# A change to a kernel

A Trainium2 kernel in Tile. Each change is traced through the code before it is run; then its result is given, and at the end why.

## The inputs

From the reference program:

~~~python
kernel_name = 'mk_gnn_resnorm_d4_gnn_r32_0a8a3d'
~~~

The reference program's inputs, by name, type and shape:

~~~text
x: float32 [3125, 256]
src: int32 [50000]
dst: int32 [50000]
edge_attr_10: float32 [50000, 10]
edge_attr_4: float32 [50000, 4]
L0_gnn_w_in: float32 [256, 256]
L0_gnn_b_in: float32 [256]
L0_gnn_ln1_g: float32 [2, 256]
L0_gnn_ln1_b: float32 [2, 256]
L0_gnn_ln2_g: float32 [2, 256]
L0_gnn_ln2_b: float32 [2, 256]
L0_gnn_wq: float32 [2, 256, 256]
L0_gnn_bq: float32 [2, 256]
L0_gnn_wk: float32 [2, 256, 256]
L0_gnn_bk: float32 [2, 256]
L0_gnn_wv: float32 [2, 256, 256]
L0_gnn_bv: float32 [2, 256]
L0_gnn_wo: float32 [2, 256, 256]
L0_gnn_bo: float32 [2, 256]
L0_gnn_w1: float32 [2, 256, 1024]
L0_gnn_b1: float32 [2, 1024]
L0_gnn_w2: float32 [2, 1024, 256]
L0_gnn_b2: float32 [2, 256]
L1_gnn_W: float32 [256, 64]
L1_gnn_Wl: float32 [4, 64]
L1_gnn_Wr: float32 [4, 64]
L1_gnn_b: float32 [64]
L2_gnn_W1: float32 [256, 256]
L2_gnn_b1: float32 [256]
L2_gnn_W2: float32 [256, 256]
L2_gnn_b2: float32 [256]
L2_gnn_a: float32 [1]
L3_gnn_w_00_0: float32 [64, 64]
L3_gnn_w_11_0: float32 [64, 64]
L3_gnn_w_01_1: float32 [64, 64]
L3_gnn_w_10_1: float32 [64, 64]
L3_gnn_fc_w1: float32 [10, 64]
L3_gnn_fc_w2: float32 [64, 1]
~~~

## The kernel

This version passes the check below. Parts that the changes do not touch are left out, as marked.

~~~python
import math
from contextlib import ExitStack
import concourse.bass as bass
import concourse.tile as tile
from concourse import mybir
from concourse.masks import make_identity
F32 = mybir.dt.float32
I32 = mybir.dt.int32
I16 = mybir.dt.int16
BF16 = mybir.dt.bfloat16
AF = mybir.ActivationFunctionType
ALU = mybir.AluOpType
AX = mybir.AxisListType
PSUM = bass.MemoryType.PSUM
DRAM = bass.MemoryType.DRAM
P = 128
D = 256
N = 3125
NN = 25
NP = NN * P
E = 50000
NT = 391
EP = NT * P
G = 5
NC = 16
TC = 25
CE = TC * P
H = 8
DH = D // H
FF = 1024
LAYERS = 2
H1, D1 = 4, 64
# ... lines 33 to 37 left out
NHI, NLO = NP // 64, 64
# ... lines 39 to 41 left out
CAP = S * P
SL = 8
W = 40
ER = 408
EL = ER * P
# ... lines 47 to 54 left out
RS = 1280
FILL = 4, 5
FILLED = 60, 220, NT
PARTS = ((0, 6), (6, 6), (12, 5))
PARTS_L = PARTS[0], (6, 2)
GP = 3
class Order:
    pass
class General:
    def __init__(self, ctx, tc, a, shared):
# ... lines 65 to 67 left out
        self.dram = ctx.enter_context(tc.tile_pool(name="dram", bufs=1, space=DRAM))
# ... lines 69 to 148 left out
            ones = cp.tile([NHI, NLO], F32, name="ones")
# ... lines 150 to 189 left out
            before = cp.tile([P, NT], F32, name="before")
# ... lines 191 to 236 left out
        group = "scatter_" + tag
# ... lines 238 to 247 left out
        o.rows = k.tile([P, NT, width], F32, name="rows_" + tag)
# ... lines 249 to 291 left out
    def sums_table(self, tag, width, fill=None):
# ... lines 293 to 301 left out
    def edge_sums(self, o, table, width, load, mult, extra=None):
        nc, tc = self.nc, self.tc
        to = table[:EP, :].rearrange("(p j) f -> p j f", p=P)
        with tc.tile_pool(name="es", bufs=2) as sp, \
                tc.tile_pool(name="esk", bufs=2, space=PSUM) as pk, \
                tc.tile_pool(name="eso", bufs=3, space=PSUM) as po:
# ... lines 308 to 319 left out
                    acc = po.tile([P, 512], F32, name="acc")
# ... lines 321 to 339 left out
        acc = psum.tile([P, width], F32, name="carry")
# ... lines 341 to 346 left out
        rows = self.dram.tile([NC * TC, P], F32, name="key_rows")
# ... lines 348 to 479 left out
    def attention_block(self, l, h, s_self, tables, o, key_rows):
        nc, tc, a = self.nc, self.tc, self.a
        q_tab, k_tab, v_tab = tables
        scale = 1.0 / math.sqrt(DH)
        W = D + H
        sums = self.sums_table(f"att{l}", W + H, (W, -BIG))
        with ExitStack() as at:
            ep = at.enter_context(tc.tile_pool(name="att2", bufs=1))
# ... lines 488 to 528 left out
        with ExitStack() as at:
# ... lines 530 to 534 left out
            b1 = cp.tile([P, FF // P], F32, name="b1f")
# ... lines 536 to 541 left out
            with tc.tile_pool(name="agg1", bufs=1) as gp, tc.tile_pool(name="agg", bufs=2) as sp, \
# ... lines 543 to 556 left out
                rz = gp.tile([P, NN, H], F32, name="rz")
# ... lines 558 to 580 left out
            with tc.tile_pool(name="ffn", bufs=2) as sp, \
                    tc.tile_pool(name="ffnp", bufs=2, space=PSUM) as pp:
                for t0, n in NODE_GROUPS:
# ... lines 584 to 594 left out
                    hid = sp.tile([P, FF // P, 4 * P], F32, name="hid")
# ... lines 596 to 622 left out
    def layer0(self, h, s_self, tables, o):
        nc, tc = self.nc, self.tc
        key_rows = self.chunk_keys(o)
        for l in range(LAYERS):
            if l:
                tables, _ = self.qkv(l, h, s_self)
# ... lines 629 to 642 left out
    def layer1(self, o):
        nc, tc, a = self.nc, self.tc, self.a
        W = D + H1
# ... lines 646 to 648 left out
        with tc.tile_pool(name="l1w", bufs=1) as cp, tc.tile_pool(name="l1s", bufs=2) as sp, \
# ... lines 650 to 654 left out
            for t in range(NN):
# ... lines 656 to 661 left out
                y_p = pp.tile([P, D1 + 2 * H1], F32, name="y_p")
# ... lines 663 to 691 left out
        with tc.tile_pool(name="l1n1", bufs=1) as cp, tc.tile_pool(name="l1n", bufs=2) as sp, \
# ... lines 693 to 697 left out
            bf = b.rearrange("p h d -> p (h d)")
            mv = cp.tile([P, NN, 2], F32, name="mv_x")
            for t in range(NN):
                res = sp.tile([P, W], F32, name="res1")
                self.node_sums(o, sums, last, t, res, W, sp, pp)
                rz = sp.tile([P, H1], F32, name="rz1")
                nc.vector.tensor_scalar(rz, res[:, D:], 1e-12, None, op0=ALU.max)
                nc.vector.reciprocal(rz, rz)
                y = sp.tile([P, D], F32, name="y1")
# ... lines 707 to 710 left out
                neg = sp.tile([P, D], F32, name="neg")
# ... lines 712 to 732 left out
    def prelu(self, out, y, slope, sp):
        nc = self.nc
        neg = sp.tile([P, D], F32, name="neg2")
        nc.vector.tensor_scalar(neg, y, 0.0, slope, op0=ALU.min, op1=ALU.mult)
        nc.vector.scalar_tensor_tensor(out, y, 0.0, neg, op0=ALU.max, op1=ALU.add)
    def layer2(self, by_src, by_dst):
        nc, tc, a = self.nc, self.tc, self.a
        with tc.tile_pool(name="l2", bufs=1) as lp:
# ... lines 741 to 743 left out
            for n in (1, 2):
# ... lines 745 to 747 left out
                with tc.tile_pool(name="l2w", bufs=1) as cp, tc.tile_pool(name="l2s", bufs=2) as sp, \
                        tc.tile_pool(name="l2p", bufs=2, space=PSUM) as pp:
                    w = self.weight(cp, a[f"L2_gnn_W{n}"], "l2_W")
                    for t in range(NN):
                        xt = self.transposed(pp, sp, src[:, t, :], "xt3")
                        y_p = pp.tile([P, D], F32, name="y2_p")
# ... lines 754 to 785 left out
    def layer3(self, o, out):
        nc, tc, a = self.nc, self.tc, self.a
        M = 64
# ... lines 789 to 791 left out
        with tc.tile_pool(name="l3w", bufs=1) as cp, tc.tile_pool(name="l3s", bufs=2) as sp, \
# ... lines 793 to 802 left out
            for t in range(NN):
# ... lines 804 to 809 left out
                y_p = pp.tile([P, 2, 4, M], F32, name="y3_p")
# ... lines 811 to 848 left out
    def run(self, out):
# ... lines 850 to 852 left out
        with tc.tile_pool(name="h", bufs=1) as hp:
            h = hp.tile([P, NN, D], F32, name="h")
            s_self = hp.tile([P, NN, H], F32, name="s_self")
            with tc.tile_pool(name="ed", bufs=1) as ep:
# ... lines 857 to 874 left out
                tables, scores = self.qkv(0, h, s_self)
# ... lines 876 to 898 left out
class Sorted(General):
# ... lines 900 to 946 left out
        for n, rows, dt in (("d", self.dst_rows, I16), ("s", self.src_rows, I32)):
# ... lines 948 to 952 left out
    def counts(self, k, cp, sp, raw):
# ... lines 954 to 956 left out
        self.put0 = k.tile([P, NT], I32, name="put0")
# ... lines 958 to 965 left out
        nc.vector.scalar_tensor_tensor(code, d, float(NP), src, op0=ALU.mult, op1=ALU.add)
        more = cp.tile([P, NT], BF16, name="more")
        seen = cp.tile([P, NT], BF16, name="seen")
# ... lines 969 to 984 left out
        nc.vector.tensor_scalar(away, seen, 0.0, None, op0=ALU.is_gt)
        pad = cp.tile([P, NT], F32, name="pad")
        nc.vector.tensor_scalar(pad, d, float(NP), None, op0=ALU.is_ge)
        nc.vector.tensor_max(away, away, pad)
        behind = cp.tile([P, NT], F32, name="behind")
        nc.gpsimd.iota(behind, pattern=[[1, NT]], base=NP * NP, channel_multiplier=NT,
                       allow_small_or_imprecise_dtypes=True)
# ... lines 992 to 995 left out
    def clear(self, z, c):
        rows = self.mat[:NP * NP, :].rearrange("(p c) o -> p (c o)", p=P)
# ... lines 998 to 1000 left out
    def zeros(self):
        z = self.keep.tile([P, ZB], BF16, name="zmat")
        self.nc.vector.memset(z, 0.0)
        self.mat = self.dram.tile([NP * NP + EP, 1], BF16, name="mat")
        return z
    def fill(self, put, j, behind=None):
        tc = self.tc
        with tc.issue_after(behind.ins) if behind else ExitStack():
            ins = tc.nc.gpsimd.indirect_dma_start(
                out=self.mat, out_offset=bass.IndirectOffsetOnAxis(ap=put, axis=0),
                in_=self.count[:, j:j + 1], in_offset=None)
        tc.declare_no_dep(ins.ins, group="fill", reason="each place is written once")
        tc.add_to_no_dep_group("fill", ins.ins)
    def load_weights(self, l):
# ... lines 1015 to 1021 left out
        w.b1 = cp.tile([P, FF // P], F32, name="b1f")
# ... lines 1023 to 1039 left out
    def load_qkv(self, l, cp):
# ... lines 1041 to 1055 left out
        def fold(pp):
            rows = cp.tile([P, D // P, P], F32, name="ln_rows")
# ... lines 1058 to 1067 left out
    def layernorm(self, sp, out, src, gain=None, bias=None):
        nc = self.nc
        mv = sp.tile([P, 2], F32, name="mv")
        self.stats(sp, src, mv)
        r = sp.tile([P, 1], F32, name="rstd")
        nc.scalar.activation(r, mv[:, 1:2], AF.Sqrt, bias=self.eps)
        nc.vector.reciprocal(r, r)
        nc.vector.tensor_scalar(out, src, mv[:, 0:1], r, op0=ALU.subtract, op1=ALU.mult)
        if gain is not None:
            nc.vector.tensor_mul(out, out, gain)
            nc.vector.tensor_add(out, out, bias)
    def normalized(self, sp, out, src):
# ... lines 1080 to 1087 left out
        nc.scalar.activation(out, src, AF.Identity, scale=r, bias=m)
    def qkv_tile(self, w, t, h, sp, pp, mp):
        xn = sp.tile([P, D], F32, name="xn")
        self.normalized(sp, xn, h)
        self.qkv_rows(w, t, xn, sp, pp, mp)
    def qkv_rows(self, w, t, xn, sp, pp, mp):
# ... lines 1094 to 1096 left out
        for c0, n in ((0, 2 * D), (2 * D, D)):
            y_p = mp.tile([P, 2 * D], F32, name="mm")
            for k in range(D // P):
                nc.tensor.matmul(y_p[:, :n], xt[:, k, :], w.w[:, k, c0:c0 + n], start=(k == 0), stop=(k == 1))
            nc.vector.tensor_add(y[:, c0:c0 + n], y_p[:, :n], w.b[:, c0:c0 + n])
        nc.sync.dma_start(w.kv[t * P:(t + 1) * P, :], y[:, D:])
        q = sp.tile([P, 3, D], BF16, name="q3")
        self.split(sp, q, y[:, :D])
# ... lines 1105 to 1115 left out
    def project_all(self, w, xs, wi, b, z, sp, ip, pp, mp, beside):
        nc = self.nc
        last = None
        for t in range(NN):
# ... lines 1120 to 1126 left out
            for c in range(2 * t, min(2 * t + 2, NP * NP // P // ZC)):
# ... lines 1128 to 1130 left out
            if last is not None:
                self.qkv_rows(w, t - 1, last, sp, pp, mp)
# ... lines 1133 to 1135 left out
            next(beside, None)
        self.qkv_rows(w, NN - 1, last, sp, pp, mp)
        for t in range(NN - LATE, NN):
            self.edges_of(t)
    def scales(self, sp, mv, n):
        nc = self.nc
        r = sp.tile([P, GP], F32, name="rstd")
        nc.scalar.activation(r[:, :n], mv[:, :n, 1], AF.Sqrt, bias=self.eps)
        yield
        nc.vector.reciprocal(r[:, :n], r[:, :n])
# ... lines 1146 to 1148 left out
    def feed(self, hs, tiles, w, nxt, sp, hp, tp, mp):
        nc, n = self.nc, len(tiles)
        K = range(D // P)
        def turned(out, src):
            t = tp.tile([P, D // P, P], F32, name="xt_p")
            for k in K:
                nc.tensor.transpose(t[:, k, :], src[:, k * P:(k + 1) * P], self.ident)
            nc.scalar.copy(out, t)
# ... lines 1157 to 1159 left out
        r, m = yield from self.scales(sp, mv, n)
        xn = hp.tile([P, GP, D], F32, name="xn3")
        for i in range(n):
            nc.scalar.activation(xn[:, i, :], hs[:, i, :], AF.Identity, scale=r[:, i:i + 1], bias=m[:, i:i + 1])
        yield
        xt = hp.tile([P, D // P, GP, P], F32, name="xt2")
        for i in range(n):
            turned(xt[:, :, i, :], xn[:, i, :])
            yield
        hid = hp.tile([P, FF // P, GP * P], F32, name="hid")
        for f in range(FF // P):
            y_p = mp.tile([P, 2 * D], F32, name="mm")
# ... lines 1172 to 1178 stand in the diff
            x0 = hp.tile([P, GP, D], F32, name="xn3")
            for i, u in enumerate(tiles):
                nc.sync.dma_start(x0[:, i, :], self.a["x"][u * P:(u + 1) * P, :])
        for i, u in enumerate(tiles):
            h = hs[:, i, :]
            nc.vector.tensor_add(h, h, w.b2)
            y_p = mp.tile([P, 2 * D], F32, name="mm")
            for f in range(FF // P):
                nc.tensor.matmul(y_p[:, :D], hid[:, f, i * P:(i + 1) * P], w.w2[:, f, :],
# ... lines 1188 to 1194 stand in the diff
                nc.sync.dma_start(self.h[u * P:(u + 1) * P, :], h)
            self.stats(sp, h, mv[:, i, :])
            yield
        r, m = yield from self.scales(sp, mv, n)
        xn = hp.tile([P, GP, D], F32, name="xn3")
        for i, u in enumerate(tiles):
            nc.scalar.activation(xn[:, i, :], hs[:, i, :], AF.Identity, scale=r[:, i:i + 1], bias=m[:, i:i + 1])
            if nxt is None:
                nc.sync.dma_start(self.h[u * P:(u + 1) * P, :], xn[:, i, :])
        yield
        if nxt is None:
            l1 = self.l1
            for i, u in enumerate(tiles):
                xt = sp.tile([P, D // P, P], F32, name="xt")
                turned(xt, xn[:, i, :])
                yield
                y_p = mp.tile([P, 2 * D], F32, name="mm")
                for k in K:
                    nc.tensor.matmul(y_p[:, :D1 + 2 * H1], xt[:, k, :], l1.w[:, k, :], start=(k == 0), stop=(k == 1))
                yt_p = mp.tile([P, 2 * D], F32, name="mm")
                for k in K:
                    nc.tensor.matmul(yt_p[:D1, :P], l1.w[:, k, :D1], xt[:, k, :], start=(k == 0), stop=(k == 1))
                nc.vector.tensor_copy(l1.xa[:, u, :D1], y_p[:, :D1])
                nc.vector.tensor_copy(l1.er[:, u, :], y_p[:, D1:D1 + 2 * H1])
                yt = sp.tile([D1, P], F32, name="yt")
                nc.scalar.copy(yt, yt_p[:D1, :P])
                nc.sync.dma_start(l1.yt[:, u * P:(u + 1) * P], yt)
                yield
            return
        for i, u in enumerate(tiles):
            xt = sp.tile([P, D // P, P], F32, name="xt")
            turned(xt, xn[:, i, :])
            yield
            y = hp.tile([P, 3 * D], F32, name="qkv")
            for c0, c in ((0, 2 * D), (2 * D, D)):
                y_p = mp.tile([P, 2 * D], F32, name="mm")
                for k in K:
                    nc.tensor.matmul(y_p[:, :c], xt[:, k, :], nxt.w[:, k, c0:c0 + c], start=(k == 0), stop=(k == 1))
                nc.vector.tensor_add(y[:, c0:c0 + c], y_p[:, :c], nxt.b[:, c0:c0 + c])
                if c0 == 0:
                    q = hp.tile([P, 3, D], BF16, name="q3")
                    nc.scalar.copy(q[:, 0, :], y[:, :D])
                yield
# ... lines 1238 to 1240 left out
            nc.scalar.copy(q[:, 1, :], rest)
# ... lines 1242 to 1245 left out
            nc.sync.dma_start(nxt.q[u * P:(u + 1) * P, :], q.rearrange("p a f -> p (a f)"))
            yield
    def attend(self, l, qw):
        tc, a, plain = self.tc, self.a, self.nc
        nc = self.nc = InOrder(tc)
        scale = 1.0 / math.sqrt(DH)
        L, KV = D + H, 2 * D + H
        with ExitStack() as at:
            pool = lambda n, b, **k: at.enter_context(tc.tile_pool(name=n, bufs=b, **k))
            kp, op, ep, sp, hp = pool("kv", 7), pool("ohp", 3), pool("oht", 2), pool("sm", 2), pool("hidp", 1)
# ... lines 1256 to 1267 stand in the diff
                if t < NN and i < len(self.parts_of(t)):
                    s0, n = self.parts_of(t)[i]
                    kv = kp.tile([P, PARTS[0][1], KV], F32, name="kv")
                    for s in range(n):
                        last = self.gather(kv[:, s, :2 * D], qw.kv, self.src[:, t, s0 + s:s0 + s + 1])
                    tiles[t].kv.append(kv)
                    behind_all[0] = last
                    return last
            def start(t):
                if t >= NN:
                    return
                s = tiles[t] = Shared()
# ... lines 1280 to 1282 left out
                s.keys = ep.tile([P, CAP], I16, name="keys", bufs=1)
# ... lines 1284 to 1288 left out
            def members(t):
                if t >= NN:
                    return
                s = tiles[t]
                s.oht = ep.tile([P, CAP], BF16, name="oht")[:, :s.n * P]
# ... lines 1294 to 1297 left out
            def scores(t):
                s = tiles[t]
                s.sc = sp.tile([P, S, H], F32, name="sc")[:, :s.n]
                for i, (h0, hn) in enumerate(self.parts_of(t)):
                    kv = s.kv[i]
                    for s0 in range(0, hn, 2):
                        n = min(2, hn - s0)
                        qe = qp.tile([P, 2, D], F32, name="qe")
                        for u in range(n):
                            for k in range(3):
                                nc.tensor.matmul(qe[:, u, :], s.slots[:, h0 + s0 + u, :], s.q[:, k, :],
                                                 start=(k == 0), stop=(k == 2))
                        nc.vector.tensor_mul(kv[:, s0:s0 + n, :D], kv[:, s0:s0 + n, :D], qe[:, :n, :])
                    nc.vector.tensor_reduce(s.sc[:, h0:h0 + hn, :],
                                            kv[:, :hn, :D].rearrange("p s (h d) -> p s h d", d=DH),
                                            AX.X, ALU.add)
                    if l == 0 and i == 0:
                        before = ep2.tile([P, S, 3 * H], F32, name="te")
                        nc.tensor.matmul(before[:, 0, :1], self.lower, self.deg[:, t:t + 1], start=True, stop=True)
                    if l == 0 and i == 1:
                        nc.vector.tensor_copy(self.row[:, t:t + 1], before[:, 0, :1])
                    pump(1)
                edges = self.scores[t % 2]
                nc.sync.dma_start(edges[:s.n * P, :].rearrange("(p s) h -> p s h", s=s.n), s.sc)
                behind = fetch(t + 1, 0) or behind_all[0]
                for c in range(FILLED[l] + t * FILL[l], FILLED[l] + (t + 1) * FILL[l]):
                    self.fill(self.put0[:, c:c + 1], c, behind)
                s.mine = sp.tile([P, W, H], F32, name="mine")
                behind_all[0] = nc.gpsimd.indirect_dma_start(
                    out=s.mine.rearrange("p w h -> p (w h)"), out_offset=None, in_=edges,
                    in_offset=bass.IndirectOffsetOnAxis(ap=self.row[:, t:t + 1], axis=0))
                s.vt = sp.tile([P, D], F32, name="vt")
                nc.sync.dma_start(s.vt, qw.kv[t * P:(t + 1) * P, D:])
            def maxima(t):
                s = tiles[t]
# ... lines 1333 to 1335 left out
                nc.vector.tensor_add(s.mine, s.mine, pen[:, :, None].to_broadcast([P, W, H]))
# ... lines 1337 to 1352 left out
            def weights(t):
# ... lines 1354 to 1360 left out
                for i, (h0, hn) in enumerate(self.parts_of(t)):
                    oh = op.tile([P, PARTS[0][1], P], F32, name="oh")
                    nc.vector.tensor_tensor(oh[:, :hn], self.iota[:, None, :].to_broadcast([P, hn, P]),
                                            self.key[:, t, h0:h0 + hn, None].to_broadcast([P, hn, P]),
                                            op=ALU.is_equal)
                    s.oh.append(oh)
            def values(t, i):
                s = tiles[t]
                if i >= len(s.kv):
                    return
                h0, hn = self.parts_of(t)[i]
                kv = s.kv[i]
                if i == 0:
                    s.acc = ap.tile([P, L], F32, name="acc")
                v = kv[:, :hn, D:2 * D].rearrange("p s (h d) -> p s h d", d=DH)
                nc.vector.tensor_mul(v, v, kv[:, :hn, 2 * D:, None].to_broadcast([P, hn, H, DH]))
                for u in range(hn):
                    nc.tensor.matmul(s.acc, s.oh[i][:, u, :], kv[:, u, D:], start=(h0 + u == 0), stop=(h0 + u == s.n - 1))
                fetch(t + 2, i + 1) if i + 1 < len(PARTS) else None
            def normal(t):
                s = tiles[t]
                rz = sp.tile([P, H], F32, name="rz")
                nc.vector.tensor_add(rz, s.cs, s.acc[:, D:])
                nc.vector.reciprocal(rz, rz)
                has = sp.tile([P, 1], F32, name="has")
                nc.vector.tensor_scalar(has, self.deg[:, t:t + 1], 0.0, None, op0=ALU.is_gt)
                nc.vector.tensor_scalar(rz, rz, has, None, op0=ALU.mult)
                head = [P, H, DH]
                vh = s.vt.rearrange("p (h d) -> p h d", d=DH)
                nc.vector.tensor_add(s.vt, s.vt, s.acc[:, :D])
                nc.vector.tensor_mul(vh, vh, rz[:, :, None].to_broadcast(head))
            def project(t):
                s = tiles[t]
                y_p = mp.tile([P, 2 * D], F32, name="mm")
                for k in range(D // P):
                    nc.tensor.matmul(y_p[:, :D], s.at[:, k, :], w.wo[:, k, :], start=(k == 0), stop=(k == 1))
                return y_p
            def put(t, y_p):
                s = tiles.pop(t)
                nc.vector.tensor_add(s.h, s.h, w.bo)
                nc.vector.tensor_add(s.h, s.h, y_p[:, :D])
                group.append(t)
                if len(group) == GP or t >= NN - 3:
                    work.append(self.feed(s.hs[:, t % GP + 1 - len(group):], list(group), w, nxt, sp, hp, tp, mp))
                    if t < NN - 2:
                        work.extend(self.radial(sp, mp) for _ in range(2 if t < GP else 1))
                    group.clear()
# ... lines 1408 to 1415 left out
            for t in range(NN + 2):
                p, pp = t - 1, t - 2
                start(t + 1)
                if 0 <= pp < NN:
                    s = tiles[pp]
# ... lines 1421 to 1424 left out
                if t < NN:
                    scores(t)
                    if t == 0:
                        fetch(1, 1)
                        fetch(1, 2)
                        w.fold(mp)
                    if t == 1:
                        nxt.fold(mp) if nxt else self.l1.fold(mp, tp)
                if 0 <= p < NN:
                    maxima(p)
                if 0 <= pp < NN:
                    normal(pp)
                    pump(1)
                    s = tiles[pp]
                    s.at = sp.tile([P, D // P, P], F32, name="xt")
                    t_p = tp.tile([P, D // P, P], F32, name="xt_p")
                    for k in range(D // P):
                        nc.tensor.transpose(t_p[:, k, :], s.vt[:, k * P:(k + 1) * P], self.ident)
                    nc.scalar.copy(s.at, t_p)
                if 0 <= p < NN:
# ... lines 1445 to 1452 stand in the diff
                    if i == 0 and 0 <= pp < NN:
                        put(pp, y_p)
                    pump(2 if l else 3) if t < NN else pump(8)
                if 0 <= p < NN:
                    s = tiles[p]
                    vh = s.vt.rearrange("p (h d) -> p h d", d=DH)
# ... lines 1459 to 1464 stand in the diff
        nc, a = self.nc, self.a
        l1, cp, wp = self.l1, self.k1, self.wp
        l1.w = wp.tile([P, D // P, D1 + 2 * H1], F32, name="l1_w")
        nc.sync.dma_start(l1.w[:, :, :D1], a["L1_gnn_W"].rearrange("(k p) f -> p k f", p=P))
        l1.wr = cp.tile([D1, 2 * H1], F32, name="l1_wr")
        nc.sync.dma_start(l1.wr[:, :H1], a["L1_gnn_Wr"])
        nc.sync.dma_start(l1.wr[:, H1:], a["L1_gnn_Wl"])
        nc.vector.memset(l1.xa[:, :, D1:], 1.0)
        def fold(mp, tp):
            t = tp.tile([P, D // P, P], F32, name="xt_p")
            for k in range(D // P):
                nc.tensor.transpose(t[:D1, k, :], l1.w[:, k, :D1], self.ident)
            wt = wp.tile([D1, D // P, P], F32, name="l1_wt")
            nc.vector.tensor_copy(wt, t[:D1])
            p = mp.tile([P, 2 * D], F32, name="mm")
# ... lines 1480 to 1483 left out
    def layer0(self, qw):
        nc = self.nc
        self.scores = []
        z = self.wp.tile([P, H], F32, name="zs")
        nc.vector.memset(z, 0.0)
        for i in range(2):
            t = self.dram.tile([CAP + P, H], F32, name=f"scores{i}")
            nc.sync.dma_start(t[CAP:, :], z)
            self.scores.append(t)
# ... lines 1493 to 1495 left out
    def split(self, sp, parts, src, name="rest"):
        nc = self.nc
        nc.scalar.copy(parts[:, 0, :], src)
        r = sp.tile([P, parts.shape[-1]], F32, name=name)
        nc.vector.tensor_sub(r, src, parts[:, 0, :])
        nc.scalar.copy(parts[:, 1, :], r)
        nc.vector.tensor_sub(parts[:, 2, :], r, parts[:, 1, :])
    def layer1(self, parts):
        nc, tc, a = self.nc, self.tc, self.a
        A1 = D1 + 1
        mat = self.mat[:NP * NP, :].rearrange("(d s) o -> d (s o)", s=NP)
        with ExitStack() as at:
            pool = lambda n, b, **k: at.enter_context(tc.tile_pool(name=n, bufs=b, **k))
            cp = pool("l1c", 1)
            xe = cp.tile([P, NN, H1, A1], F32, name="xe")
            fe = cp.tile([P, NN, 2 * H1], F32, name="fe")
# ... lines 1512 to 1514 left out
            bf = b.rearrange("p h d -> p (h d)")
            l1 = self.l1
            er, xa = l1.er, l1.xa
            yt = cp.tile([D1, NP], F32, name="yt_s")
            for c in range(0, NP, 5 * P):
                nc.sync.dma_start(yt[:, c:c + 5 * P], l1.yt[:, c:c + 5 * P])
            wlb = cp.tile([D1, H1, P], F32, name="l1_wlb")
            nc.vector.tensor_copy(wlb, l1.wr[:, H1:, None].to_broadcast([D1, H1, P]))
            ones = cp.tile([P, 1], F32, name="l1_one")
            nc.vector.memset(ones, -1.0)
# ... lines 1525 to 1527 left out
            nc.vector.tensor_sub(half, self.ident[:2 * H1, H1:2 * H1], self.ident[:2 * H1, :H1])
            nc.vector.tensor_scalar(half, half, 0.4, None, op0=ALU.mult)
            fr, mid = cp.tile([P, NN, H1], F32, name="fr"), cp.tile([P, H1], F32, name="l1_mid")
            with tc.tile_pool(name="l1f", bufs=1, space=PSUM) as fp:
                top_p = fp.tile([2 * H1, P], F32, name="top_p")
                nc.tensor.transpose(top_p, top, self.ident)
                most = cp.tile([2 * H1, 1], F32, name="l1_most")
                nc.vector.tensor_reduce(most, top_p, AX.X, ALU.max)
                rows = cp.tile([2 * H1, P], F32, name="l1_rows")
                nc.vector.tensor_copy(rows, most.to_broadcast([2 * H1, P]))
                mid_p = fp.tile([P, H1], F32, name="mid_p")
                nc.tensor.matmul(mid_p, rows, half, start=True, stop=True)
# ... lines 1540 to 1542 left out
            for h in range(H1):
                nc.scalar.activation(fr[:, :, h], er[:, :, h], AF.Exp, scale=0.8, bias=mid[:, h:h + 1])
            nc.scalar.activation(fe, er, AF.Exp, scale=0.2)
            for h in range(H1):
                nc.vector.tensor_mul(xe[:, :, h, :], xa, fe[:, :, h:h + 1].to_broadcast([P, NN, A1]))
            lp, ep, mp, op, sp = pool("l1l", 2), pool("l1e", 4), pool("l1m", 4), pool("l1o", 1), pool("l1n", 2)
            ap, pp = pool("l1a", 1, space=PSUM), pool("l1t", 2, space=PSUM)
            def scores(s0, h0):
                el = lp.tile([P, 2, RS], F32, name="el")
                for h in range(2):
                    for c in range(s0, min(s0 + RS, NP), 512):
                        n = min(512, s0 + RS - c, NP - c)
                        e_p = pp.tile([P, 512], F32, name="r_p")
                        nc.tensor.matmul(e_p[:, :n], wlb[:, h0 + h, :], yt[:, c:c + n], start=True, stop=True)
# ... lines 1557 to 1600 stand in the diff
                        nc.tensor.transpose(r_p[:, h, :], ot[:, h, u * P - s0:(u + 1) * P - s0],
                                            self.ident[:A1, :A1])
                    rz = sp.tile([P, H1], F32, name="rz1")
                    own = fe[:, u, H1:]
                    nc.vector.tensor_mul(rz, r_p[:, :, D1], own)
                    nc.vector.tensor_scalar(rz, rz, 1e-12, None, op0=ALU.max)
                    nc.vector.reciprocal(rz, rz)
                    nc.vector.tensor_mul(rz, rz, own)
                    y = sp.tile([P, D], F32, name="y1")
                    nc.vector.tensor_mul(y.rearrange("p (h d) -> p h d", d=D1), r_p[:, :, :D1],
                                         rz[:, :, None].to_broadcast([P, H1, D1]))
                    nc.vector.tensor_add(y, y, bf)
                    neg = sp.tile([P, D], F32, name="neg")
                    nc.vector.tensor_scalar(neg, y, 0.0, None, op0=ALU.min)
                    nc.scalar.activation(neg, neg, AF.Exp)
                    nc.vector.scalar_tensor_tensor(y, y, 0.0, neg, op0=ALU.max, op1=ALU.add)
                    x = self.x[:, u, :]
# ... lines 1618 to 1623 stand in the diff
        mat = self.mat[:NP * NP, :].rearrange("(d s) o -> d (s o)", s=NP)
        n = CT * P
        chunks = [(c * CT, CT) for c in range(NN // CT)]
        if last:
            alone = mp.tile([P, CT, n], BF16, name="m2t", bufs=3).rearrange("p c (x o) -> p (c x) o", o=P)
            nc.sync.dma_start(alone, mat[:, NP - P:].rearrange("(b p) o -> p b o", p=P))
            chunks[-1:] = [(NN - CT, CT - 1), (NN - 1, 1)]
# ... lines 1631 to 1656 stand in the diff
        nc, tc, a = self.nc, self.tc, self.a
        with ExitStack() as at:
            pool = lambda n, b, **k: at.enter_context(tc.tile_pool(name=n, bufs=b, **k))
            cp, mp, sp = pool("l2c", 1), pool("l2m", 8), pool("l2s", 2)
            ap, pp = pool("l2a", 1, space=PSUM), pool("l2p", 1, space=PSUM)
            slope = self.bcast(cp, a["L2_gnn_a"], 1, "slope")
            ws = [self.weight(cp, a[f"L2_gnn_W{n}"], f"l2_W{n}") for n in (1, 2)]
            bs = [self.bcast(cp, a[f"L2_gnn_b{n}"], D, f"l2_b{n}") for n in (1, 2)]
            mids = cp.tile([P, NN, 3, D], BF16, name="mids")
            num = cp.tile([P, NN, 5], F32, name="num2")
            out_inv = cp.tile([P, NN], F32, name="out_inv")
            def summed(acc, scale):
                y = sp.tile([P, D], F32, name="y2")
                nc.scalar.activation(y, acc[:, :D], AF.Copy, scale=scale)
                nc.vector.scalar_tensor_tensor(y, acc[:, D:], scale, y, op0=ALU.mult, op1=ALU.add)
# ... lines 1672 to 1675 left out
            for n in (0, 1):
                def to_dst(t, acc):
                    y = summed(acc, self.inv[:, t:t + 1])
# ... lines 1679 to 1682 left out
                    self.split(sp, mids[:, t], w_p)
                def to_src(t, acc):
                    y = summed(acc, out_inv[:, t:t + 1])
                    nc.vector.tensor_add(y, y, bs[n])
                    if n == 0:
                        self.prelu(y, y, slope, sp)
                        self.split(sp, parts[:, t], y)
# ... lines 1690 to 1694 left out
                    self.layernorm(sp, x, y)
                    self.l3_row(tab, t, sp)
                self.conv(True, parts, mp, ap, None if n else tally, to_dst)
                if n == 0:
# ... lines 1699 to 1702 left out
                    nc.vector.reciprocal(out_inv, out_inv)
                    nc.vector.tensor_mul(out_inv, out_inv, has)
                self.conv(False, mids, mp, ap, None, to_src, last=(n == 1))
    def load_edge_weights(self, cp):
# ... lines 1707 to 1715 left out
        ew.next = 0
        self.rows = self.dram.tile([EL, 4], F32, name="e_w4")
        self.ew = ew
    def radial(self, sp, mp):
        nc, a, ew, F = self.nc, self.a, self.ew, 64
        b0 = ew.next
        ew.next = b1 = min(b0 + RB, EB)
        if b0 == b1:
            return
        emb = sp.tile([10 * RU, RB, P], F32, name="emb", bufs=1)
        if (RU - 1) * EB + b1 > NT:
            nc.vector.memset(emb, 0.0)
        for u in range(RU):
            n = min(b1 - b0, NT - u * EB - b0)
            if n > 0:
                nc.sync.dma_start(emb[10 * u:10 * (u + 1), :n, :].rearrange("k b e -> k (b e)"),
                                  a["edge_attr_10"][:, (u * EB + b0) * P:(u * EB + b0 + n) * P])
        yield
        for b in range(b0, b1):
            p = mp.tile([P, 2 * D], F32, name="mm")
            nc.tensor.matmul(p[:, :RU * F], emb[:, b - b0, :], ew.w1.rearrange("k u f -> k (u f)"),
                             start=True, stop=True)
            hs = sp.tile([P, RU, F], F32, name="rad_h")
            nc.scalar.activation(hs.rearrange("p u f -> p (u f)"), p[:, :RU * F], AF.Silu,
                                 scale=1.0 / math.sqrt(10.0))
# ... lines 1741 to 1743 left out
    def edge_weights(self, cp, pp):
        nc, a, rows = self.nc, self.a, self.rows
        assert self.ew.next == EB
        z = cp.tile([P, P, 4], F32, name="w4", bufs=1)
        nc.vector.memset(z[:ER - NT], 0.0)
        nc.sync.dma_start(rows[EP:, :].rearrange("(r p) i -> r p i", p=P), z[:ER - NT])
        rad = self.ew.rad.rearrange("p u b -> p (u b)")
        for c in range(LCH):
            n = min(P, NT - c * P)
            attr = cp.tile([P, P, 4], F32, name="attr")
            nc.sync.dma_start(attr[:, :n], a["edge_attr_4"][:, c * P:c * P + n, :])
            nc.vector.tensor_mul(attr[:, :n], attr[:, :n], rad[:, c * P:c * P + n, None].to_broadcast([P, n, 4]))
            tp = pp.tile([P, 2 * D], F32, name="r_p")
            tp = tp.rearrange("p (i e) -> p i e", i=4)
            for i in range(4):
                nc.tensor.transpose(tp[:n, i, :], attr[:, :n, i], self.ident)
            o = cp.tile([P, P, 4], F32, name="w4", bufs=1)
            nc.scalar.copy(o[:n].rearrange("r p i -> r i p"), tp[:n])
            nc.sync.dma_start(rows[c * P * P:(c * P + n) * P, :].rearrange("(r p) i -> r p i", p=P), o[:n])
            yield
# ... lines 1764 to 1770 left out
    def layer3(self, tab, out):
        nc, tc, a = self.nc, self.tc, self.a
        M = 64
# ... lines 1774 to 1832 left out
    def prepare(self, rows, test):
        nc, tc = self.nc, self.tc
        self.h = self.dram.tile([NP, D], F32, name="h")
        with ExitStack() as at:
# ... lines 1837 to 1844 left out
            ip, pp, mp = pool("ina", 1, space=PSUM), pool("inp", 2, space=PSUM), pool("inm", 2, space=PSUM)
# ... lines 1846 to 1852 left out
            beside = self.counts(cp, pool("cn", 1), pool("cn2", 2), raw)
# ... lines 1854 to 1860 left out
    def run(self, ctx, out):
# ... lines 1862 to 1883 left out
        with tc.tile_pool(name="xp", bufs=1) as xp:
            self.x = xp.tile([P, NN, D], F32, name="x")
            with tc.tile_pool(name="parts", bufs=1) as pp:
                parts = pp.tile([P, NN, 3, D], BF16, name="parts")
# ... lines 1888 to 1893 left out
    def tile(self, shape, dtype, name):
        return (self.mm if name == "mm" else self.small).tile(shape, dtype, name=name)
class Gnn:
    def __init__(self, ctx, tc, a):
# ... lines 1898 to 1901 left out
        self.dram = ctx.enter_context(tc.tile_pool(name="edram", bufs=1, space=DRAM))
        self.k = k
        sh.ident = k.tile([P, P], F32, name="ident")
# ... lines 1905 to 1945 left out
    def test(self, pp):
# ... lines 1947 to 1949 left out
        with tc.tile_pool(name="te", bufs=1) as cp:
# ... lines 1951 to 1957 left out
            _, nxt = shifted(1)
            _, far = shifted(W)
            ci, _ = shifted(CAP)
# ... lines 1961 to 1972 left out
            tiles = []
# ... lines 1974 to 1981 left out
            ones = cp.tile([P, 1], F32, name="ones1")
# ... lines 1983 to 2019 left out
        elif name in ("L1_gnn_Wl", "L1_gnn_Wr"):
# ... lines 2021 to 2035 left out
~~~

## The check

Each version is built for the chip and then run in the instruction-level simulator with its race detector on. The run must end, and the outputs must be finite and agree with the reference within bounds. A version can fail by a data race, a semaphore race, a deadlock, NaN or inf, wrong values, a read of memory that it has not written, or a refusal by the build. The simulator fills memory that was never written with NaN and refuses most reads of bytes that still belong to an earlier tile. Tile gives a tile its slot at its first write; tiles of one tag take their slots in the order in which the code first writes them, while other ready work may be reordered; a deadlock over slots is found when the kernel is built.

## Change 1, to the kernel above

~~~diff
--- before.py
+++ after.py
@@ -1172,7 +1172,7 @@
             for k in K:
                 nc.tensor.matmul(y_p[:, :n * P], w.w1[:, k, f * P:(f + 1) * P],
                                  xt[:, k, :n, :].rearrange("p t e -> p (t e)"), start=(k == 0), stop=(k == 1))
-            nc.scalar.activation(hid[:, f, :n * P], y_p[:, :n * P], AF.Gelu, bias=w.b1[:, f:f + 1])
+            self.mark = nc.scalar.activation(hid[:, f, :n * P], y_p[:, :n * P], AF.Gelu, bias=w.b1[:, f:f + 1])
             yield
         mv = sp.tile([P, GP, 2], F32, name="mv3")
         if nxt is None:
@@ -1188,7 +1188,7 @@
                                  start=(f == 0), stop=(f == FF // P - 1))
                 if f == FF // P // 2 - 1:
                     yield
-            nc.vector.tensor_add(h, h, y_p[:, :D])
+            self.mark = nc.vector.tensor_add(h, h, y_p[:, :D])
             if nxt is None:
                 nc.vector.tensor_add(h, h, x0[:, i, :])
             else:
@@ -1256,12 +1256,15 @@
             qp, ap = pool("qe", 2, space=PSUM), pool("acc", 2, space=PSUM)
             ep2, tp = pool("te", 1, space=PSUM), pool("tp", 1, space=PSUM)
             mp = pool("mm", 2, space=PSUM)
-            work, tiles, group, behind_all = [], {}, [], [None]
+            work, tiles, group, behind_all, late = [], {}, [], [None], []
             def pump(n):
                 while work and n:
                     try:
                         next(work[0])
                         n -= 1
+                        for c in late[:2]:
+                            self.fill(self.put0[:, c:c + 1], c, self.mark)
+                        del late[:2]
                     except StopIteration:
                         work.pop(0)
             def fetch(t, i):
@@ -1445,8 +1448,8 @@
                     weights(p)
                 if 0 <= pp < NN:
                     y_p = project(pp)
-                for c in range(FILLED[l] + NN * FILL[l], FILLED[l + 1] if t == NN else 0):
-                    self.fill(self.put0[:, c:c + 1], c, behind_all[0])
+                if t == NN:
+                    late.extend(range(FILLED[l] + NN * FILL[l], FILLED[l + 1]))
                 for i in range(len(PARTS)):
                     if 0 <= p < NN:
                         values(p, i)
@@ -1459,6 +1462,8 @@
                     nc.vector.tensor_mul(vh, vh, s.cs[:, :, None].to_broadcast([P, H, DH]))
                 members(t + 1)
             pump(1000)
+            for c in late:
+                self.fill(self.put0[:, c:c + 1], c, self.mark)
         self.nc = plain
         return nxt
     def load_l1(self):
@@ -1557,44 +1562,7 @@
                         nc.scalar.activation(el[:, h, c - s0:c - s0 + n], e_p[:, :n], AF.Exp, scale=0.8,
                                              bias=low[:, h0 + h:h0 + h + 1])
                 return el
-            blocks = [(s0, h0) for s0 in range(0, NP, RS) for h0 in range(0, H1, 2)]
-            els = [scores(*blocks[0])]
-            for s0 in range(0, NP, RS):
-                R = min(RS, N - s0)
-                ot = op.tile([A1, H1, RS], F32, name="ot")
-                if R < min(RS, NP - s0):
-                    nc.vector.memset(ot[:, :, R:NP - s0], 1.0)
-                for h0 in range(0, H1, 2):
-                    accs = {}
-                    for h in (h0, h0 + 1):
-                        for c in range(0, R, 512):
-                            acc = ap.tile([A1, 512], F32, name=f"acc{h - h0}_{c}")
-                            accs[h, c] = acc
-                    el = els.pop()
-                    beside = self.edge_weights(sp, pp) if (s0, h0) == blocks[1] else iter(())
-                    for t in range(NN):
-                        if t == NN // 2 and (s0, h0) != blocks[-1]:
-                            els.append(scores(*blocks[blocks.index((s0, h0)) + 1]))
-                        if t % 5 == 2:
-                            next(beside, None)
-                        if s0 == h0 == 0:
-                            nc.sync.dma_start(self.x[:, t, :], self.h[t * P:(t + 1) * P, :])
-                        m = mp.tile([P, RS], BF16, name="m1")
-                        nc.sync.dma_start(m[:, :R], mat[t * P:(t + 1) * P, s0:s0 + R])
-                        for h in (h0, h0 + 1):
-                            e = ep.tile([P, RS], F32, name="e")
-                            nc.scalar.activation(e[:, :R], el[:, h - h0, :R], AF.Relu, scale=fr[:, t, h:h + 1],
-                                                 bias=ones)
-                            nc.vector.scalar_tensor_tensor(e[:, :R], e[:, :R], 1.0, m[:, :R],
-                                                           op0=ALU.add, op1=ALU.mult)
-                            for c in range(0, R, 512):
-                                n = min(512, R - c)
-                                nc.tensor.matmul(accs[h, c][:, :n], xe[:, t, h, :], e[:, c:c + n],
-                                                 start=(t == 0), stop=(t == NN - 1))
-                    for h in (h0, h0 + 1):
-                        for c in range(0, R, 512):
-                            n = min(512, R - c)
-                            nc.scalar.copy(ot[:, h, c:c + n], accs[h, c][:, :n])
+            def finished(s0, ot):
                 for u in range(s0 // P, min(s0 + RS, NP) // P):
                     r_p = pp.tile([P, 512], F32, name="r_p")[:, :H1 * A1].rearrange("p (h d) -> p h d", h=H1)
                     for h in range(H1):
@@ -1618,6 +1586,54 @@
                     nc.vector.scalar_tensor_tensor(y, y, -1.0, x, op0=ALU.add, op1=ALU.add)
                     self.layernorm(sp, x, y)
                     self.split(sp, parts[:, u], x)
+                    yield
+            behind = iter(())
+            blocks = [(s0, h0) for s0 in range(0, NP, RS) for h0 in range(0, H1, 2)]
+            els = [scores(*blocks[0])]
+            for s0 in range(0, NP, RS):
+                R = min(RS, N - s0)
+                for h0 in range(0, H1, 2):
+                    accs = {}
+                    for h in (h0, h0 + 1):
+                        for c in range(0, R, 512):
+                            acc = ap.tile([A1, 512], F32, name=f"acc{h - h0}_{c}")
+                            accs[h, c] = acc
+                    el = els.pop()
+                    beside = self.edge_weights(sp, pp) if (s0, h0) == blocks[1] else iter(())
+                    for t in range(NN):
+                        if t == NN // 2 and (s0, h0) != blocks[-1]:
+                            els.append(scores(*blocks[blocks.index((s0, h0)) + 1]))
+                        if t % 5 == 2:
+                            next(beside, None)
+                        if t % 2 == 1:
+                            next(behind, None)
+                        if s0 == h0 == 0:
+                            nc.sync.dma_start(self.x[:, t, :], self.h[t * P:(t + 1) * P, :])
+                        m = mp.tile([P, RS], BF16, name="m1")
+                        nc.sync.dma_start(m[:, :R], mat[t * P:(t + 1) * P, s0:s0 + R])
+                        for h in (h0, h0 + 1):
+                            e = ep.tile([P, RS], F32, name="e")
+                            nc.scalar.activation(e[:, :R], el[:, h - h0, :R], AF.Relu, scale=fr[:, t, h:h + 1],
+                                                 bias=ones)
+                            nc.vector.scalar_tensor_tensor(e[:, :R], e[:, :R], 1.0, m[:, :R],
+                                                           op0=ALU.add, op1=ALU.mult)
+                            for c in range(0, R, 512):
+                                n = min(512, R - c)
+                                nc.tensor.matmul(accs[h, c][:, :n], xe[:, t, h, :], e[:, c:c + n],
+                                                 start=(t == 0), stop=(t == NN - 1))
+                    for _ in behind:
+                        pass
+                    if h0 == 0:
+                        ot = op.tile([A1, H1, RS], F32, name="ot")
+                        if R < min(RS, NP - s0):
+                            nc.vector.memset(ot[:, :, R:NP - s0], 1.0)
+                    for h in (h0, h0 + 1):
+                        for c in range(0, R, 512):
+                            n = min(512, R - c)
+                            nc.scalar.copy(ot[:, h, c:c + n], accs[h, c][:, :n])
+                behind = finished(s0, ot)
+            for _ in behind:
+                pass
     def conv(self, turned, parts, mp, ap, seen, done, last=False):
         nc = self.nc
         CT = 5
@@ -1631,26 +1647,30 @@
         for c, (t0, many) in enumerate(chunks):
             accs = []
             for i in range(many):
-                acc = ap.tile([P, 2 * D], F32, name=f"cv{i}")
+                acc = ap.tile([P, 2 * D], F32, name="cv", bufs=6)
                 accs.append(acc)
-            for b in range(NN):
+            for b0 in range(0, NN, CT):
+                rows = range(b0, b0 + CT)
                 if last and t0 == NN - 1:
-                    m = alone[:, b, :]
-                elif not turned:
-                    m = mp.tile([P, n], BF16, name="m2")
-                    nc.sync.dma_start(m[:, :many * P], mat[b * P:(b + 1) * P, t0 * P:(t0 + many) * P])
+                    ms = {b: alone[:, b, :] for b in rows}
+                elif turned:
+                    mt = mp.tile([P, CT, n], BF16, name="m2t", bufs=3)
+                    nc.sync.dma_start_transpose(mt, mat[c * n:(c + 1) * n, b0 * P:b0 * P + n])
+                    ms = {b: mt[:, b - b0, :] for b in rows}
                 else:
-                    if b % CT == 0:
-                        mt = mp.tile([P, CT, n], BF16, name="m2t", bufs=3)
-                        nc.sync.dma_start_transpose(mt, mat[c * n:(c + 1) * n, b * P:b * P + n])
-                    m = mt[:, b % CT, :]
+                    ms = {}
+                    for b in rows:
+                        ms[b] = m = mp.tile([P, n], BF16, name="m2", bufs=12)
+                        nc.sync.dma_start(m[:, :many * P], mat[b * P:(b + 1) * P, t0 * P:(t0 + many) * P])
                 if seen is not None:
-                    seen(m, b, c)
+                    for b in rows:
+                        seen(ms[b], b, c)
                 for i in range(many):
-                    block = m[:, i * P:(i + 1) * P]
-                    nc.tensor.matmul(accs[i], block, parts[:, b, :2, :].rearrange("p a f -> p (a f)"),
-                                     start=(b == 0), stop=False)
-                    nc.tensor.matmul(accs[i][:, :D], block, parts[:, b, 2, :], start=False, stop=(b == NN - 1))
+                    for b in rows:
+                        block = ms[b][:, i * P:(i + 1) * P]
+                        nc.tensor.matmul(accs[i], block, parts[:, b, :2, :].rearrange("p a f -> p (a f)"),
+                                         start=(b == 0), stop=False)
+                        nc.tensor.matmul(accs[i][:, :D], block, parts[:, b, 2, :], start=False, stop=(b == NN - 1))
             for i in range(many):
                 done(t0 + i, accs[i])
     def layer2(self, parts, tab):
~~~

### Trace

1. Hunks in order.
 - `feed`, two places: stores the Gelu activation, then the `h += y_p` add, in `self.mark`. No buffer changes.
 - `attend`, `pump`: new list `late`; two fills follow each step of a work generator.
 - `attend`, at `t == NN`, ahead of the `values` loop: the fill loop becomes `late.extend(...)`. After `pump(1000)` the rest of `late` is filled. Touches `mat`, `put0`, `count`.
 - `layer1`: the per-row-tile tail becomes generator `finished(s0, ot)`, stepped at odd `t` of a later block. `ot` is now made after the t loop. Tags `ot`, `r_p`, `rz1`, `y1`, `neg`, `acc*`.
 - `conv`: five tags `cv{i}` become one tag `cv` with `bufs=6`; `m2` goes from the pool's 8 to `bufs=12`; the b loop is cut in fives with `i` outside `b`.

2. Fills: is each column still filled once? For l=0 the range is 60+25·4=160 to 220; for l=1 it is 220+25·5=345 to 391. The old loop had end 0 except at `t == NN`, so its set was the same. `late[:2]` is a copy, `del late[:2]` removes exactly those, and the closing loop takes what remains. The list is local to one `attend` call, so l=1 starts empty. With `pump(8)` three times at t=25, up to 48 columns go there. Every column is covered once.

3. Does `self.mark` exist at the first late fill? `late` is empty until t=25. The first group of three is complete when `put(2, ...)` runs at t=4, and pumping goes through its eight Gelu steps long before t=25. `feed` takes `self.nc` at its first `next`, when it is `InOrder(tc)`. That wrapper's body is left out, but `behind_all[0] = nc.gpsimd.indirect_dma_start(...)` is also taken through it and then used as `behind.ins`, so it hands instructions back.

4. What does `tc.issue_after(behind.ins)` do when the mark is on ScalarE or VectorE and the fill is on GpSimd? The edge is given only to instructions on the named instruction's engine, so the fill may receive none. Then it is merely free to be scheduled earlier. Its operands `put0` and `count` are tracked tiles, and `fill` puts only fills in the group "fill", so the dependencies on the clear of `mat` and on the later `mat` reads in `layer1` stay. If an edge is added, the mark is traced before the fill, so it points backwards and no cycle forms. Data order does not rest on this edge. The same covers the late fills' completion: layer1's reads are traced after all of them, since `pump(1000)` and the closing loop lie inside `attend`.

5. `layer1`, is `ot` whole and alive? `op` has one slot. Block (0,0): `behind` is empty; `ot` is made, heads 0 and 1 are copied. Block (0,2): heads 2 and 3 are copied into the same `ot`, as `h0 == 0` is false. Then `behind = finished(0, ot)`. Block (1280,0): next at t=1,3,...,23, 12 calls for 10 row tiles (u=0..9); then `for _ in behind` drains; only then is the new `ot` made and written. So the old tile's last transposes are traced before the new first write, and the slot passes in order. In the last trip s0=2560, R=565, NP-s0=640: the memset covers 565:640 and the copies cover 0:512 and 512:565, so u=20..24 read written bytes only. The final drain stands inside the `with`, so all 25 `parts[:, u]` are written before `layer2`.

6. Can `finished` see changed variables? It takes `s0` and `ot` as parameters; `h`, `u`, `y`, `x`, `rz` are its own locals, and `fe`, `bf`, `parts`, `sp`, `pp` are not rebound. `self.x[:, u, :]` is loaded for every t in block (0,0), two blocks before the first step.

7. Slots of `r_p` (2) with three users: scores' `e_p`, edge weights and `finished`. In `finished` the tile is written by four transposes, last read by the `y` multiply, and the yield comes after `split`. The edge-weights tile is copied out before its yield. None is held over a yield, so interleaving cannot cross holds. Banks: six `acc` tags plus two `r_p` = 8, as before. Transposes between the accumulating matmuls go to another bank; the Trainium skill says a `first_mm` clears only the bank that it writes, so open sums stay.

8. Could `acc` slots deadlock? Matmuls of (1280,0) need the copies of (0,2) into the old `ot`, already traced and needing nothing later. Copies of (1280,0) need the old `ot` released, which needs transposes traced earlier with free-running `r_p`. No cycle.

9. `conv` banks: each `cv` tile is 512 fp32 = 2 KiB, one bank, so six banks where there were five. `pp = pool("l2p", 1)` has its tags in left-out lines; it may hold two at most. The printed name `w_p`, and one transpose tile in the style of General's layer 2, would make two, total 8. A third tag would refuse the build; the lines are left out, and no printed line shows a third.

10. `cv` slots: chunk 0 takes slots 0–4, chunk 1's first tile takes the sixth, and its second waits for `done(0, accs[0])`, traced earlier. First writes run in `i` order because i=0's five b matmuls come first at b0=0. The `last` call has four tiles and then one; same order. The work in `done` uses `pp`, not `cv`. No cycle.

11. Accumulation: for each i, b runs 0..4, 5..9, ..., 20..24; `start` only at b=0, `stop` at b=24 on the second matmul. The first matmul writes all 512 columns, the next adds to :256. Each i has its own bank, so no start clears another's bits. The sum order per accumulator is unchanged.

12. Operands: turned, `c*n` equals t0·128 as its chunks are five wide, and `mt[:, b - b0, :]` is the old `mt[:, b % CT, :]`. Not turned, `m2` is written for `many*P` columns and read for i<many. Alone, `alone[:, b, :]` is 128 wide with many=1. `seen` still gets every b once. Five live `m2` tiles fit twelve slots; one live `mt` fits three.

13. Space: `m2` grows by 4·1280 = 5120 bytes per partition in layer 2. Its visible large tiles: mids 38400, m2 15360, m2t 19200, weights 4096 and biases 2048, about 79 KB. Layer 1, under the same `x` and `parts`, holds xe 26000, yt 12800, el 20480, e 20480, m1 10240, ot 20480, about 110 KB, and passes. The small layer-2 tiles do not close that gap.

14. Weighing: the forecast is a pass. The riskiest new access is the delayed read of `ot` while the next block runs; `for _ in behind: pass` ahead of the new `op.tile` closes it. What remains open is the PSUM total of 8 banks with `l2p` unseen, and a mark on another engine passed to `issue_after`.

Verdict before the run: it passes the check (chance of passing: 85 in 100).

### Result

The version passed the check. It also gave the right result on a Trainium2 chip.

## Why change 1 passed

A near version read memory that it had not written, or went out of bounds:

~~~text
RuntimeError: Attempt to read data for sbuf tensor parts_18430 (id: 2079) accessed memory that's potentially conflicting with
  - wqkv_2331 (line 1042, 
~~~

From that version to this one:

~~~diff
--- before.py
+++ after.py
@@ -1564,29 +1564,28 @@
                 return el
             def finished(s0, ot):
-                pass
-            for u in range(s0 // P, min(s0 + RS, NP) // P):
-                r_p = pp.tile([P, 512], F32, name="r_p")[:, :H1 * A1].rearrange("p (h d) -> p h d", h=H1)
-                for h in range(H1):
-                    nc.tensor.transpose(r_p[:, h, :], ot[:, h, u * P - s0:(u + 1) * P - s0],
-                                        self.ident[:A1, :A1])
-                rz = sp.tile([P, H1], F32, name="rz1")
-                own = fe[:, u, H1:]
-                nc.vector.tensor_mul(rz, r_p[:, :, D1], own)
-                nc.vector.tensor_scalar(rz, rz, 1e-12, None, op0=ALU.max)
-                nc.vector.reciprocal(rz, rz)
-                nc.vector.tensor_mul(rz, rz, own)
-                y = sp.tile([P, D], F32, name="y1")
-                nc.vector.tensor_mul(y.rearrange("p (h d) -> p h d", d=D1), r_p[:, :, :D1],
-                                     rz[:, :, None].to_broadcast([P, H1, D1]))
-                nc.vector.tensor_add(y, y, bf)
-                neg = sp.tile([P, D], F32, name="neg")
-                nc.vector.tensor_scalar(neg, y, 0.0, None, op0=ALU.min)
-                nc.scalar.activation(neg, neg, AF.Exp)
-                nc.vector.scalar_tensor_tensor(y, y, 0.0, neg, op0=ALU.max, op1=ALU.add)
-                x = self.x[:, u, :]
-                nc.vector.scalar_tensor_tensor(y, y, -1.0, x, op0=ALU.add, op1=ALU.add)
-                self.layernorm(sp, x, y)
-                self.split(sp, parts[:, u], x)
-                yield
+                for u in range(s0 // P, min(s0 + RS, NP) // P):
+                    r_p = pp.tile([P, 512], F32, name="r_p")[:, :H1 * A1].rearrange("p (h d) -> p h d", h=H1)
+                    for h in range(H1):
+                        nc.tensor.transpose(r_p[:, h, :], ot[:, h, u * P - s0:(u + 1) * P - s0],
+                                            self.ident[:A1, :A1])
+                    rz = sp.tile([P, H1], F32, name="rz1")
+                    own = fe[:, u, H1:]
+                    nc.vector.tensor_mul(rz, r_p[:, :, D1], own)
+                    nc.vector.tensor_scalar(rz, rz, 1e-12, None, op0=ALU.max)
+                    nc.vector.reciprocal(rz, rz)
+                    nc.vector.tensor_mul(rz, rz, own)
+                    y = sp.tile([P, D], F32, name="y1")
+                    nc.vector.tensor_mul(y.rearrange("p (h d) -> p h d", d=D1), r_p[:, :, :D1],
+                                         rz[:, :, None].to_broadcast([P, H1, D1]))
+                    nc.vector.tensor_add(y, y, bf)
+                    neg = sp.tile([P, D], F32, name="neg")
+                    nc.vector.tensor_scalar(neg, y, 0.0, None, op0=ALU.min)
+                    nc.scalar.activation(neg, neg, AF.Exp)
+                    nc.vector.scalar_tensor_tensor(y, y, 0.0, neg, op0=ALU.max, op1=ALU.add)
+                    x = self.x[:, u, :]
+                    nc.vector.scalar_tensor_tensor(y, y, -1.0, x, op0=ALU.add, op1=ALU.add)
+                    self.layernorm(sp, x, y)
+                    self.split(sp, parts[:, u], x)
+                    yield
             behind = iter(())
             blocks = [(s0, h0) for s0 in range(0, NP, RS) for h0 in range(0, H1, 2)]
~~~

The place most easily broken is the move of the row-tile tail into `finished`. That tail ends in `self.split(sp, parts[:, u], x)`, the only printed writer of `parts` ahead of `layer2`. Here the loop and its `yield` stand inside `finished`, so `layer1` stays an ordinary function. The steps at odd `t`, `for _ in behind` ahead of each new `ot`, and the last drain run row tiles 0–9, 10–19 and 20–24, so all 25 parts are written.

In the near version `finished` holds only `pass`, and the loop with its `yield` sits in `layer1` itself. By Python's rule that makes `layer1` a generator function: a plain call executes none of its body. The fault is then not an early read of one row tile. Nothing in `layer1` is traced, and `parts` is not written ahead of `layer2`'s first read of it. `layer2` then reads `parts` in bytes that an earlier weight tile used, as the message says: a read of `parts_18430` conflicts with `wqkv_2331`. The calling line is left out, but both versions share it, and the passing `layer1` returns nothing that a caller could step, so the call is a bare one. That also explains why the unset `s0` in that loop raised no error first.

The rule that decides is Python's, seen in the code; the message supplies the stale read.

The trace in hindsight. The forecast was right. Step 5 decided it: it follows `behind` through both drains and finds all 25 `parts[:, u]` written; step 6 keeps the tail's names local to `finished`. One step is false. Step 10 says "The `last` call has four tiles and then one"; its chunks are 5, 5, 5, 5, 4 and 1 tiles, and the slot argument still holds. The other numbers recount, among them 160, 345, 565, six plus two banks, 79,104 and 110,480 bytes. Step 9 guessed at `l2p` tags in left-out lines, step 3 at `InOrder`, and step 13 at the small tiles. The pass settles that the PSUM and SBUF totals fit and that a ScalarE or VectorE mark is accepted by `issue_after`.

To carry over. When a block is moved into a generator, check which function encloses its `yield`, and that every write in its body is drained before the first reader; a `yield` left in the outer function stops that whole function from running at a plain call.
